# Decoder layer with paged attention, routed low-rank experts and per-slot adapters

A Trainium2 kernel in raw Bass, and a series of changes to it. Each change is traced through the code, then its result is given.

The kernel runs three phases, `project`, `attend` and `finish`, each a block in which every engine has its own instruction stream and counted semaphores order the streams. `project` forms rotated queries and keys and the values and spills them to DRAM, and `attend` works through 512 units, one for each of 64 sequences and 8 key heads, with two halves of `probs`, `scores` and similar buffers in alternation. `finish` takes 16 tiles of 128 tokens through the output projection and three low-rank layers. There the scalar engine's `upper` and the vector engine's `lower` split each chunk of 8 heads into `o_hi[:, c % 2]` and `o_lo[:, c % 2]`, counted by `o_hi_done` and `o_split`. The tensor engine's `fill` slips the next tile's `heads` between the steps of the current tile's `chain`, and `chunk_done` returns a half for rewriting.

## The inputs

The reference program's inputs, by name, type and shape:

~~~text
x: float32 [64, 32, 512]
itok_Bx16_0_63: int32 [64, 16]
itok_B_207_1644: int32 [64]
itok_B_0_7: int32 [64]
itok_B_0_23: int32 [64]
itok_B_4_50: int32 [64]
L0_cond_Wq: float32 [4096, 512]
L0_cond_Wk: float32 [1024, 512]
L0_cond_Wv: float32 [1024, 512]
L0_cond_Wo: float32 [512, 4096]
L0_cond_q_norm_w: float32 [128]
L0_cond_k_norm_w: float32 [128]
L0_cond_k_cache: float32 [64, 32, 8, 128]
L0_cond_v_cache: float32 [64, 32, 8, 128]
L1_cond_W: float32 [512, 512]
L1_cond_Wr: float32 [8, 512]
L1_cond_A: float32 [8, 16, 512]
L1_cond_B: float32 [8, 512, 16]
L2_cond_W: float32 [512, 512]
L2_cond_b: float32 [512]
L2_cond_lora_As: float32 [32, 512, 16]
L2_cond_lora_Bs: float32 [32, 16, 512]
L3_cond_A: float32 [64, 512, 16]
L3_cond_B: float32 [64, 16, 512]
~~~

## The kernel

This version passes the check below. Parts that the changes do not touch are left out, as marked.

~~~python
from contextlib import ExitStack
import concourse.bass as bass
from concourse import mybir
from concourse.alu_op_type import AluOpType as ALU
ACT = mybir.ActivationFunctionType
AX = mybir.AxisListType
F32 = mybir.dt.float32
F32R = mybir.dt.float32r
I32 = mybir.dt.int32
U32 = mybir.dt.uint32
P = 128
B, S, D = 64, 32, 512
DC = D // P
TOK = B * S
TB = P // S
NT = TOK // P
HQ, HK, HD = 32, 8, 128
REP = HQ // HK
NPP, PSIZE, PAGES = 16, 32, 64
L = NPP * PSIZE
KEYS = L + S
KC = L // P
ROWS = REP * S
SLICE = 512
NQ, NK, NV = HQ * HD // SLICE, HK * HD // SLICE, HK * HD // SLICE
NSL = NQ + NK + NV
HS = SLICE // HD
HALF = HD // 2
SCALE = float(HD) ** -0.5
RMS_EPS = 1e-6
NEG = -1e30
OWN_KEY = -3.0e9
E, R1 = 8, 16
LANG_BIAS = 5.0
MOE_SCALING = 2.0
R2, LORA_SCALING = 16, 2.0
R3 = 16
TWO_PI_HI, TWO_PI_MID, TWO_PI_LO = 6.28125, 0.0019350051879882812, 3.0199157663446332e-07
ROUND = 12582912.0
PI_IN = 3.1415925
def at_least(engine, sem, value):
    if not (isinstance(value, int) and value <= 0):
        engine.wait_ge(sem, value)
def decoder(nc, x_t, x_rows, w_qkv, wo_t, q_norm_w, k_norm_w, inv_freq, k_pages, v_rows, block_table, seqlens,
            lang, slot2, slot3, w1_t, wr_a_t, b1_rows, w2_t, bias2, a2_rows, b2_rows, b3_rows, a3_rows, out):
    with ExitStack() as whole:
        def sem(name):
            return whole.enter_context(nc.semaphore(name))
        ident = whole.enter_context(nc.sbuf_tensor("ident", [P, P], F32))
        q_dram = nc.dram_tensor("q_spill", (B, HD, HQ * S), F32, kind="Internal").ap()
        k_dram = nc.dram_tensor("k_spill", (B, HD, HK * S), F32, kind="Internal").ap()
        v_dram = nc.dram_tensor("v_spill", (TOK, HK * HD), F32, kind="Internal").ap()
        o_dram = nc.dram_tensor("o_spill", (B, HD, HQ * S), F32, kind="Internal").ap()
        with ExitStack() as ctx:
            def sb(name, shape, dt=F32):
                return ctx.enter_context(nc.sbuf_tensor(name, shape, dt))
# ... lines 57 to 67 left out
def project(nc, sem, ident, seq_f, pages, page_row, in_page_i, key_index, x_t, w_qkv, q_norm_w, k_norm_w, inv_freq,
            block_table, seqlens, q_dram, k_dram, v_dram):
    MM_BANKS = 4
    QUARTER = 4
    PAIRS = NSL // 2
    PS = 2 * NT
    with ExitStack() as ctx:
        def sb(name, shape, dt=F32):
            return ctx.enter_context(nc.sbuf_tensor(name, shape, dt))
# ... lines 77 to 101 left out
        TRIG = NT * HALF
        def trig_view(ap):
            return ap.rearrange("p (t f) -> p t f", f=HALF)
# ... lines 105 to 110 left out
        acc = [ctx.enter_context(nc.psum_tensor(f"acc{i}", [P, SLICE], F32)) for i in range(MM_BANKS)]
        flip = [ctx.enter_context(nc.psum_tensor(f"flip{i}", [P, SLICE], F32)) for i in range(2)]
# ... lines 113 to 139 left out
        KIND = ["q"] * (NQ // 2) + ["k"] * (NK // 2) + ["v"] * (NV // 2)
        QKS = (NQ + NK) * NT
        def over_pairs(engine, emit):
            emit(0, "q", None)
            with engine.Fori(1, NQ // 2) as p:
                emit(p, "q", "q")
            for p in range(NQ // 2, PAIRS):
                emit(p, KIND[p], KIND[p - 1])
        with nc.Block() as block:
# ... lines 149 to 188 left out
            def _(pool):
# ... lines 190 to 209 left out
                def table(to, trig, w):
                    nc.gpsimd.tensor_mul(to, trig[:, :, :], w.unsqueeze(1).broadcast_to([P, NT, HALF]))\
                        .then_inc(tables_k, 1)
# ... lines 213 to 218 left out
                def emit(p, kind, before):
                    for j in range(PS):
# ... lines 221 to 224 left out
                        if splits and t == 3:
                            pool.wait_ge(w_in[1 - par], 16 * p + 16 if par == 0 else 16 * p + 32)
                            at_least(pool, mm_done, NT * (s - 1))
                        lag = kind if j >= 2 else before
                        if lag in ("q", "k"):
                            m, i = n - 2, j % 2
                            pool.wait_ge(drained, m + 1)
                            at_least(pool, roped_done, m - 1)
                            cr = crossed[lag]
# ... lines 234 to 241 left out
            @block.scalar
            def _(act):
                for q in range(NT // QUARTER):
                    act.wait_ge(x_in[q % 2], 16 * (q // 2 + 1))
                    cols = slice(q * QUARTER * P, (q + 1) * QUARTER * P)
                    nc.scalar.activation(x_hi[:, :, cols], x_raw[:, q % 2], ACT.Copy).then_inc(x_hi_done, 1)
                    if q == 0:
                        act.wait_ge(angles_done, 1)
                        nc.scalar.activation(sin[:, :, :], reduced[:, :, :], ACT.Sin).then_inc(trig_done, 1)
                        nc.scalar.activation(nsin[:, :, :], reduced[:, :, :], ACT.Sin, scale=-1.0).then_inc(trig_done, 1)
                        act.wait_ge(angles_done, 2)
                        nc.scalar.activation(cos[:, :, :], angle[:, :, :], ACT.Sin).then_inc(trig_done, 1)
                def emit(p, kind, before):
                    for j in range(PS):
                        n = p * PS + j
                        lag, i = (kind if j >= 1 else before), (j - 1) % 2
                        if lag in ("q", "k"):
                            act.wait_ge(summed, n)
                            nc.scalar.activation(rms[:, i], sumsq[:, i], ACT.Sqrt, bias=eps[:, 0:1], scale=1.0 / HD)\
                                .then_inc(rooted, 1)
                        if kind != "v":
                            act.wait_ge(mm_done, n + 1)
                            nc.scalar.activation(squares[:, j % 2], acc[j % MM_BANKS][:, :].rearrange(
                                "p (h d) -> p h d", d=HD), ACT.Square).then_inc(squared, 1)
                        if lag in ("q", "k"):
                            act.wait_ge(rstd_done, n)
                            at_least(act, roped_done, n - 2)
                            for h in range(HS):
                                last = nc.scalar.activation(normed[:, i, h],
                                                            acc[(j - 1) % MM_BANKS][:, h * HD:(h + 1) * HD],
                                                            ACT.Copy, scale=rstd[:, i, h:h + 1])
                            last.then_inc(drained, 1)
                        if kind == "v":
                            act.wait_ge(mm_done, n + 1)
                            t = j % NT
                            if t % QUARTER == 0:
                                g = t // QUARTER
                                s = p * 2 + j // NT
                                act.wait_ge(stored[g % 2], 16 * (s * 2 + g // 2))
                            nc.scalar.activation(stage[:, (t // QUARTER) % 2, (t % QUARTER) * SLICE:(t % QUARTER + 1) * SLICE],
                                                 acc[j % MM_BANKS][:, :], ACT.Copy).then_inc(staged_v, 1)
                over_pairs(act, emit)
            @block.vector
            def _(dve):
                steps = [0]
                def link(ins):
                    steps[0] += 1
                    ins.then_inc(table_step, 1)
                    dve.wait_ge(table_step, steps[0])
# ... lines 291 to 317 left out
                for i in range(TB):
                    q = slice(PSIZE * i, PSIZE * (i + 1))
                    nc.vector.tensor_scalar(page_row[q, :].rearrange("p (b c) -> p b c", c=KC),
                                            pages[q, :].rearrange("p (b c i) -> p b c i", c=KC, i=TB)[:, :, :, i],
                                            float(PSIZE), None, ALU.mult)
                def lower(q):
                    dve.wait_ge(x_hi_done, q + 1)
                    cols = slice(q * QUARTER * P, (q + 1) * QUARTER * P)
                    nc.vector.tensor_tensor(x_lo[:, :, cols], x_raw[:, q % 2], x_hi[:, :, cols].bitcast(F32),
                                            ALU.subtract).then_inc(x_split, 1)
# ... lines 328 to 338 left out
                def emit(p, kind, before):
                    if kind == "k":
                        dve.wait_ge(tables_k, 4)
                    for j in range(PS):
# ... lines 343 to 351 left out
                        if lag in ("q", "k"):
# ... lines 353 to 355 left out
                            nc.vector.tensor_tensor(part_s[:, :, :], normed[:, i],
                                                    straight[lag][:, t].unsqueeze(1).broadcast_to([P, HS, HD]),
                                                    ALU.mult).then_inc(straight_done, 1)
                            dve.wait_ge(straight_done, m + 1)
                            dve.wait_ge(crossed_done, m + 1)
# ... lines 361 to 376 left out
            def _(pe):
                pe.wait_ge(ident_done, 2)
                def emit(p, kind, before):
                    for j in range(PS):
                        n = p * PS + j
                        par, t = j // NT, j % NT
                        if t == 0:
                            pe.wait_ge(w_split, DC * (p * 2 + par) + DC)
                        if isinstance(p, int) and p == 0 and par == 0 and t % QUARTER == 0:
                            pe.wait_ge(x_split, t // QUARTER + 1)
                        if kind == "v":
                            if j < MM_BANKS:
                                pe.wait_ge(drained, n - MM_BANKS + 1)
                            else:
                                pe.wait_ge(staged_v, j - MM_BANKS + 1)
                        else:
                            at_least(pe, drained, n - MM_BANKS + 1)
                        bank = acc[j % MM_BANKS][:, :]
                        for c in range(DC):
                            toks = slice(t * P, (t + 1) * P)
                            pe.matmul(bank, x_hi[:, c, toks], w_hi[:, par, c], start=c == 0, stop=False)
                            pe.matmul(bank, x_hi[:, c, toks], w_lo[:, par, c], start=False, stop=False)
                            last = pe.matmul(bank, x_lo[:, c, toks], w_hi[:, par, c], start=False, stop=c == DC - 1)
                        last.then_inc(mm_done, 1)
                        lag = kind if j >= 3 else before
                        if lag in ("q", "k"):
                            m, i = n - 3, (j - 3) % 2
                            pe.wait_ge(roped_done, m + 1)
                            at_least(pe, staged_qk, m - 1)
                            for h in range(HS):
                                last = pe.transpose(flip[i][:, h * P:(h + 1) * P], roped[:, i, h], ident[:, :])
                            last.then_inc(flipped, 1)
                over_pairs(pe, emit)
def attend(nc, sem, ident, seq_f, pages, page_row, in_page_i, key_index, k_pages, v_rows, q_dram, k_dram, v_dram, o_dram):
    UNITS = 2 * HK
    PAIRS = B // 2
    SLOTS = NPP + 1
    CUT = 9 * PSIZE
    BANK = 512
    with ExitStack() as ctx:
        def sb(name, shape, dt=F32):
            return ctx.enter_context(nc.sbuf_tensor(name, shape, dt))
        def ps(name, shape):
            return ctx.enter_context(nc.psum_tensor(name, shape, F32))
# ... lines 421 to 457 left out
        QK_DMAS = 2 + NPP
        def over_pairs(engine, emit, tail=None):
            emit(0, True)
            with engine.Fori(1, PAIRS) as p:
                emit(p, False)
            if tail:
                tail(PAIRS)
        with nc.Block() as block:
            @block.sync
            def _(sp):
                def store(p, par, b):
                    sp.wait_ge(o_out, b * HK + HK)
                    sp.dma_start(o_dram[bass.ds(b, 1)].rearrange("b d n -> (b d) n"),
                                 o_t[:, par].rearrange("p g n -> p (g n)")).then_inc(o_stored[par], 16)
                def emit(p, first):
                    for par in range(2):
                        b = p * 2 + par
                        at_least(sp, scored, (b - 1) * HK)
                        sp.dma_start(q_t[:, par].rearrange("p g n -> p (g n)"),
                                     q_dram[bass.ds(b, 1)].rearrange("b d n -> (b d) n")).then_inc(qk_in[par], 16)
                        sp.dma_start(k_t[:, par, NPP].rearrange("p g n -> p (g n)"),
                                     k_dram[bass.ds(b, 1)].rearrange("b d n -> (b d) n")).then_inc(qk_in[par], 16)
                        _, page = nc.values_load_multi_w_load_instructions(
                            pages[0:1, bass.ds(b * NPP, NPP)], engines=[mybir.EngineType.SP], min_val=0,
                            max_val=PAGES - 1, skip_runtime_bounds_check_because="the table names pages of the cache")
                        for i in range(NPP):
                            sp.dma_start(k_t[:, par, i].rearrange("p g n -> p (g n)"),
                                         k_pages[bass.ds(page[i], 1)].rearrange("b d n -> (b d) n"))\
                                .then_inc(qk_in[par], 16)
                        at_least(sp, summed, (b - 1) * HK)
                        sp.dma_start(v_own[:, par], v_dram[bass.ds(b * S, S), :]).then_inc(v_own_in[par], 16)
                        if not first:
                            store(p, par, b - 2)
                def tail(p):
                    for par in range(2):
                        store(p, par, p * 2 + par - 2)
                    for par in range(2):
                        sp.wait_ge(o_stored[par], 16 * PAIRS)
                over_pairs(sp, emit, tail)
            @block.gpsimd
            def _(pool):
                def emit(p, first):
                    for par in range(2):
                        b = p * 2 + par
                        at_least(pool, summed, (b - 1) * HK)
                        nc.gpsimd.tensor_add(v_row[:, par], page_row[:, bass.ds(b * KC, KC)],
                                             in_page_i[:, :].broadcast_to([P, KC])).then_inc(v_named, 1)
                        at_least(pool, masked_in, b)
                        pool.wait_ge(v_named, b + 1)
                        nc.gpsimd.tensor_sub(past[:, :], key_index[:, :],
                                             seq_f[:, bass.ds(b, 1)].broadcast_to([P, KEYS])).then_inc(past_done, 1)
                        for c in range(KC):
                            pool.indirect_dma_start(
                                out=v_c[:, par, c], out_offset=None, in_=v_rows[:, :],
                                in_offset=bass.IndirectOffsetOnAxis(ap=v_row[:, par, c:c + 1], axis=0))\
                                .then_inc(v_in[par], 16)
                over_pairs(pool, emit)
            @block.scalar
            def _(act):
                def pt_evacuate(n, i):
                    act.wait_ge(turned, n + 1)
                    at_least(act, summed, n - 1)
                    nc.scalar.activation(p_t[:, i, 2:4].rearrange("p c n -> p (c n)"), pt_b[:, 0:2 * ROWS], ACT.Copy)
                    nc.scalar.activation(p_t_own[:, i], pt_b[0:S, 2 * ROWS:3 * ROWS], ACT.Copy).then_inc(pt_b_out, 1)
                def o_evacuate(n, p, j):
                    par, g = (j // HK) % 2, j % HK
                    act.wait_ge(summed, n + 1)
                    if g == 0:
                        at_least(act, o_stored[par], p * 16)
                    nc.scalar.activation(o_t[:, par, g], o_banks[j % 2][:, 0:ROWS], ACT.Copy).then_inc(o_out, 1)
                def emit(p, first):
                    for j in range(UNITS):
                        n = p * UNITS + j
                        if not (first and j < 2):
                            pt_evacuate(n - 2, j % 2)
                        if not (first and j < 3):
                            o_evacuate(n - 3, p if j >= 3 else p - 1, (j - 3) % UNITS)
                        act.wait_ge(masked, n + 1)
                        at_least(act, turned, n - 1)
                        nc.scalar.activation(probs[:, j % 2], scores[:, j % 2], ACT.Exp, scale=-1.0,
                                             bias=neg_max[:, j % 2:j % 2 + 1],
                                             accum_out=row_sum[:, j % 2:j % 2 + 1]).then_inc(weighed, 1)
                def tail(p):
                    n = p * UNITS
                    for j in range(3):
                        if j < 2:
                            pt_evacuate(n + j - 2, j % 2)
                        o_evacuate(n + j - 3, p - 1, (j - 3) % UNITS)
                over_pairs(act, emit, tail)
            @block.vector
            def _(dve):
                def pt_evacuate(n, i):
                    dve.wait_ge(turned, n + 1)
                    at_least(dve, summed, n - 1)
                    nc.vector.tensor_copy(p_t[:, i, 0:2].rearrange("p c n -> p (c n)"), pt_a[:, 0:2 * ROWS])\
                        .then_inc(pt_a_out, 1)
                def invert(n, i):
                    dve.wait_ge(weighed, n + 1)
                    nc.vector.reciprocal(inv_sum[:, i:i + 1], row_sum[:, i:i + 1]).then_inc(inverted, 1)
                def normalise(n, i):
                    nc.vector.tensor_scalar(probs[:, i], probs[:, i], inv_sum[:, i:i + 1], None, ALU.mult)\
                        .then_inc(normed, 1)
                def emit(p, first):
                    for j in range(UNITS):
                        n = p * UNITS + j
                        par, g, i = j // HK, j % HK, j % 2
                        if not (first and j < 2):
                            pt_evacuate(n - 2, i)
                        if g == 0:
                            b = p * 2 + par
                            dve.wait_ge(past_done, b + 1)
                            nc.vector.tensor_scalar(mask[:, par], past[:, :], 0.0, NEG, ALU.is_ge, ALU.mult)\
                                .then_inc(masked_in, 1)
                            dve.wait_ge(masked_in, b + 1)
                        if not (first and j < 1):
                            invert(n - 1, 1 - i)
                            dve.wait_ge(inverted, n)
                            dve.wait_ge(scored, n + 1)
                            normalise(n - 1, 1 - i)
                        else:
                            dve.wait_ge(scored, n + 1)
                        nc.vector.tensor_tensor_reduce(out=scores[:, i], in0=s_run[i], in1=mask[:, par],
                                                       scale=-SCALE, scalar=3.0e38, op0=ALU.add, op1=ALU.min,
                                                       accum_out=neg_max[:, i:i + 1]).then_inc(masked, 1)
                def tail(p):
                    n = p * UNITS
                    pt_evacuate(n - 2, 0)
                    invert(n - 1, 1)
                    dve.wait_ge(inverted, n)
                    normalise(n - 1, 1)
                    pt_evacuate(n - 1, 1)
                over_pairs(dve, emit, tail)
            @block.tensor
            def _(pe):
                def score(n, p, j):
                    par, g, i = j // HK, j % HK, j % 2
                    if g == 0:
                        pe.wait_ge(qk_in[par], 16 * QK_DMAS * (p + 1))
# ... lines 596 to 598 left out
                    pe.matmul(s_banks[i][:, BANK:BANK - CUT + KEYS], q_t[:, par, g], k_t[:, par, CUT // PSIZE:, g],
                              start=True, stop=True).then_inc(scored, 1)
                def weigh_values(n, p, j):
                    par, g, i = (j // HK) % 2, j % HK, j % 2
# ... lines 603 to 614 left out
                def turn(n, i):
# ... lines 616 to 618 left out
                    for c in range(KC):
                        pe.transpose((pt_a, pt_b)[c // 2][:, (c % 2) * ROWS:(c % 2 + 1) * ROWS],
                                     probs[:, i, c * P:(c + 1) * P], ident[:, :])
                    pe.transpose(pt_b[0:S, 2 * ROWS:3 * ROWS], probs[:, i, L:KEYS], ident[:, :]).then_inc(turned, 1)
                def emit(p, first):
                    for j in range(UNITS):
                        n = p * UNITS + j
                        score(n, p, j)
                        if not (first and j < 2):
                            weigh_values(n - 2, p if j >= 2 else p - 1, (j - 2) % UNITS)
                        if not (first and j < 1):
                            turn(n - 1, (j - 1) % 2)
                def tail(p):
                    n = p * UNITS
                    weigh_values(n - 2, p - 1, UNITS - 2)
                    turn(n - 1, 1)
                    weigh_values(n - 1, p - 1, UNITS - 1)
                over_pairs(pe, emit, tail)
def finish(nc, sem, ident, o_dram, x_rows, wo_t, lang, slot2, slot3, w1_t, wr_a_t, b1_rows, w2_t, bias2,
           a2_rows, b2_rows, b3_rows, a3_rows, out):
    CH = 8
    NCH = HQ // CH
    ER = E * R1
    LOWS = TB * R2
    GATE_STEPS = 10
    assert R2 == R3
    with ExitStack() as ctx:
        def sb(name, shape, dt=F32):
            return ctx.enter_context(nc.sbuf_tensor(name, shape, dt))
        def ps(name, shape):
            return ctx.enter_context(nc.psum_tensor(name, shape, F32))
# ... lines 650 to 709 left out
        LAYERS = 3
        WO_PIECE = TB * CH * S // D
        WO_PIECES = HQ // WO_PIECE
        with nc.Block() as block:
            @block.sync
            def _(sp):
                for k in range(WO_PIECES):
# ... lines 717 to 719 left out
                    if k == NCH - 1:
                        for i, ids in enumerate((slot2, slot3)):
                            sp.dma_start(slots[0:1, :, i], ids.rearrange("(o t a) -> o t a", o=1, a=TB)).then_inc(slots_in, 16)
                        for a in range(TB):
                            sp.dma_start(lang_i[S * a:S * (a + 1), :], lang[a::TB].partition_broadcast(S),
                                         allow_slow_non_contiguous=True).then_inc(lang_in, 16)
                    if k == NCH:
                        sp.dma_start(w1[:, :, :], w1_t).then_inc(w_small_in, 16)
# ... lines 728 to 739 left out
                def load_x(t):
                    sp.dma_start(x_in[:, :], x_rows[bass.ds(t * P, P), :]).then_inc(x_rows_in, 16)
                def gather(t, i, wait):
                    rows_d, rows_u = (a2_rows, b3_rows)[i], (b2_rows, a3_rows)[i]
# ... lines 744 to 747 left out
                    if wait:
                        sp.wait_ge(wide_done, (t - 1) * LAYERS + 2 + i)
                    for a in range(TB):
                        sp.dma_start(down[:, a].rearrange("p c r -> p (c r)"),
                                     rows_d[bass.ds(slot[a], 1)].rearrange("s p n -> (s p) n")).then_inc(down_in[i], 16)
                        sp.dma_start(up[R2 * a:R2 * (a + 1), :],
                                     rows_u[bass.ds(slot[a], 1)].rearrange("s r n -> (s r) n")).then_inc(up_in[i], 16)
                def store(t):
                    sp.wait_ge(x4_done, t + 1)
                    sp.dma_start(out[bass.ds(t * P, P), :], x4[:, :]).then_inc(out_stored, 16)
                for c in range(NCH):
                    load_chunk(0, c)
# ... lines 760 to 763 left out
                for c in range(NCH):
                    load_chunk(1, c)
                def follow(t, ahead):
                    sp.wait_ge(x1_done, t + 1)
                    load_x(t + 1)
# ... lines 769 to 782 left out
            @block.gpsimd
            def _(pool):
                nc.gpsimd.iota(expert_i[:, :], [[1, E]], base=0, channel_multiplier=0).then_inc(expert_set, 1)
                for own in (own2, own3):
                    nc.gpsimd.memset(own[:, :, :], 0.0).then_inc(own_set, 1)
                pool.wait_ge(own_set, 2)
                for own, scale in ((own2, LORA_SCALING), (own3, 1.0)):
                    for a in range(TB):
                        nc.gpsimd.memset(own[S * a:S * (a + 1), a, :], scale).then_inc(own_set, 1)
                def add_bias(t):
                    pool.wait_ge(x2_done, t + 1)
                    nc.gpsimd.tensor_add(x2_bias[:, :], x2[:, :], bias[:, :]).then_inc(x2b_done, 1)
                pool.wait_ge(w_small_in, 16 * 5)
                with pool.Fori(0, NT) as t:
                    add_bias(t)
            @block.scalar
            def _(act):
                for k in range(WO_PIECES):
                    act.wait_ge(raw_in[k % NCH], 16 * (k // NCH + 1))
                    nc.scalar.activation(wo_hi[:, k * WO_PIECE:(k + 1) * WO_PIECE, :],
                                         raw[:, k % NCH].rearrange("p (h n) -> p h n", n=D), ACT.Copy).then_inc(wo_hi_done, 1)
                def upper(t, c):
                    k = t * NCH + c
                    act.wait_ge(raw_in[c], 16 * (WO_PIECES // NCH) + 16 * t + 16)
                    at_least(act, chunk_done, k - 1)
                    nc.scalar.activation(o_hi[:, c % 2].rearrange("p h (b s) -> p b h s", s=S),
                                         raw[:, c].rearrange("p (b h s) -> p b h s", b=TB, s=S), ACT.Copy)\
                        .then_inc(o_hi_done, 1)
                def x_turn_out(t, layer):
                    act.wait_ge(x_turned, t * LAYERS + layer + 1)
                    nc.scalar.activation(x_t[:, :, :].rearrange("p c n -> p (c n)"), turn[:, :], ACT.Copy).then_inc(xt_out, 1)
                def low_turn_out(t, layer):
                    rows = ER if layer == 0 else LOWS
                    act.wait_ge(low_turned, t * LAYERS + layer + 1)
                    nc.scalar.activation(low_t[0:rows, :], turn[0:rows, 0:P], ACT.Copy).then_inc(low_out, 1)
                def chain(t, ahead, beyond):
                    if ahead:
                        upper(t + 1, 1)
                    x_turn_out(t, 0)
                    act.wait_ge(gap_done, t + 1)
                    nc.scalar.activation(ratio[:, :], gap[:, :], ACT.Exp).then_inc(ratio_done, 1)
                    low_turn_out(t, 0)
                    if ahead:
                        upper(t + 1, 2)
                    x_turn_out(t, 1)
                    low_turn_out(t, 1)
                    if ahead:
                        upper(t + 1, 3)
                    x_turn_out(t, 2)
                    low_turn_out(t, 2)
                    if beyond:
                        upper(t + 2, 0)
                for c in range(NCH):
                    upper(0, c)
                upper(1, 0)
                with act.Fori(0, NT - 2) as t:
                    chain(t, True, True)
                chain(NT - 2, True, False)
                chain(NT - 1, False, False)
            @block.vector
            def _(dve):
                for k in range(WO_PIECES):
                    dve.wait_ge(wo_hi_done, k + 1)
                    nc.vector.tensor_tensor(wo_lo[:, k * WO_PIECE:(k + 1) * WO_PIECE, :],
                                            raw[:, k % NCH].rearrange("p (h n) -> p h n", n=D),
                                            wo_hi[:, k * WO_PIECE:(k + 1) * WO_PIECE, :].bitcast(F32), ALU.subtract)\
                        .then_inc(wo_split, 1)
                dve.wait_ge(expert_set, 1)
                dve.wait_ge(lang_in, 16 * TB)
                nc.vector.tensor_copy(expert[:, :], expert_i[:, :]).then_inc(lang_set, 1)
                nc.vector.tensor_copy(lang_f[:, :], lang_i[:, :]).then_inc(lang_set, 1)
                dve.wait_ge(lang_set, 2)
                def lower(t, c):
                    k = t * NCH + c
                    dve.wait_ge(o_hi_done, k + 1)
                    nc.vector.tensor_tensor(o_lo[:, c % 2].rearrange("p h (b s) -> p b h s", s=S),
                                            raw[:, c].rearrange("p (b h s) -> p b h s", b=TB, s=S),
                                            o_hi[:, c % 2].bitcast(F32).rearrange("p h (b s) -> p b h s", s=S),
                                            ALU.subtract).then_inc(o_split, 1)
                def chain(t, ahead, beyond):
                    links = [0]
                    def link(ins):
                        links[0] += 1
                        ins.then_inc(gate_step, 1)
                        dve.wait_ge(gate_step, t * GATE_STEPS + links[0])
                    dve.wait_ge(chunk_done, t * NCH + NCH)
                    dve.wait_ge(x_rows_in, t * 16 + 16)
                    nc.vector.tensor_tensor(x1[:, :], proj[:, :], x_in[:, :], ALU.add).then_inc(x1_done, 1)
                    if ahead:
                        lower(t + 1, 1)
                    link(nc.vector.tensor_scalar(lang_bias[:, :], expert[:, :], lang_f[:, bass.ds(t, 1)], LANG_BIAS,
                                                 ALU.is_equal, ALU.mult))
                    dve.wait_ge(slim_done, t * LAYERS + 1)
                    link(nc.vector.tensor_tensor(logits[:, :], slim[:, 0:E], lang_bias[:, :], ALU.add))
                    nc.vector.tensor_reduce(highest[:, :], logits[:, :], AX.X, ALU.max)
                    link(nc.vector.max(top[:, :], logits[:, :]))
                    nc.vector.tensor_tensor(gap[:, :], top[:, 1:2], highest[:, :], ALU.subtract).then_inc(gap_done, 1)
                    link(nc.vector.max_index(top_i[:, :], top[:, :], logits[:, :]))
                    link(nc.vector.tensor_copy(top_f[:, :], top_i[:, :]))
                    dve.wait_ge(ratio_done, t + 1)
                    link(nc.vector.tensor_scalar(denom[:, :], ratio[:, :], 1.0, 1.0 / MOE_SCALING, ALU.add, ALU.mult))
                    link(nc.vector.reciprocal(gate[:, 0:1], denom[:, :]))
                    link(nc.vector.tensor_tensor(gate[:, 1:2], gate[:, 0:1], ratio[:, :], ALU.mult))
                    link(nc.vector.tensor_scalar(gates1[:, :], expert[:, :], top_f[:, 0:1], gate[:, 0:1], ALU.is_equal, ALU.mult))
                    link(nc.vector.tensor_scalar(gates[:, :], expert[:, :], top_f[:, 1:2], gate[:, 1:2], ALU.is_equal, ALU.mult))
                    assert links[0] == GATE_STEPS
                    nc.vector.tensor_tensor(gates[:, :], gates[:, :], gates1[:, :], ALU.add).then_inc(gates_done, 1)
                    dve.wait_ge(gates_done, t + 1)
                    nc.vector.tensor_tensor(low[:, :].rearrange("p (e r) -> p e r", r=R1),
                                            slim[:, E:E + ER].rearrange("p (e r) -> p e r", r=R1),
                                            gates[:, :].unsqueeze(2).broadcast_to([P, E, R1]), ALU.mult).then_inc(low_done, 1)
                    if ahead:
                        lower(t + 1, 2)
                    dve.wait_ge(wide_done, t * LAYERS + 1)
                    nc.vector.tensor_tensor(x2[:, :], wide[:, :], x1[:, :], ALU.add).then_inc(x2_done, 1)
                    dve.wait_ge(slim_done, t * LAYERS + 2)
                    nc.vector.tensor_tensor(low[:, 0:LOWS], slim[:, 0:LOWS], own2[:, :, :].rearrange("p a r -> p (a r)"),
                                            ALU.mult).then_inc(low_done, 1)
                    if ahead:
                        lower(t + 1, 3)
                    dve.wait_ge(wide_done, t * LAYERS + 2)
                    dve.wait_ge(x2b_done, t + 1)
                    nc.vector.tensor_tensor(x3[:, :], wide[:, :], x2_bias[:, :], ALU.add).then_inc(x3_done, 1)
                    dve.wait_ge(slim_done, t * LAYERS + 3)
                    nc.vector.tensor_tensor(low[:, 0:LOWS], slim[:, 0:LOWS], own3[:, :, :].rearrange("p a r -> p (a r)"),
                                            ALU.mult).then_inc(low_done, 1)
                    if beyond:
                        lower(t + 2, 0)
                    dve.wait_ge(wide_done, t * LAYERS + 3)
                    at_least(dve, out_stored, t * 16)
                    nc.vector.tensor_tensor(x4[:, :], wide[:, :], x3[:, :], ALU.add).then_inc(x4_done, 1)
                dve.wait_ge(own_set, 2 + 2 * TB)
                for c in range(NCH):
                    lower(0, c)
                lower(1, 0)
                chain(0, True, True)
                with dve.Fori(1, NT - 2) as t:
                    chain(t, True, True)
                chain(NT - 2, True, False)
                chain(NT - 1, False, False)
            @block.tensor
            def _(pe):
                def heads(t, h0, h1):
                    for h in range(h0, h1):
                        c, k = h // CH, t * NCH + h // CH
                        if h % CH == 0:
                            pe.wait_ge(o_split, k + 1)
                        i = h % CH
                        pe.matmul(proj[:, :], o_hi[:, c % 2, i], wo_hi[:, h], start=h == 0, stop=False)
                        pe.matmul(proj[:, :], o_hi[:, c % 2, i], wo_lo[:, h], start=False, stop=False)
                        last = pe.matmul(proj[:, :], o_lo[:, c % 2, i], wo_hi[:, h], start=False, stop=h == HQ - 1)
                        if i == CH - 1:
                            last.then_inc(chunk_done, 1)
                def chain(t, ahead):
                    at = [0]
                    def fill(n):
                        if ahead:
                            heads(t + 1, at[0], at[0] + n)
                            at[0] += n
                    for layer, (x, done) in enumerate(((x1, x1_done), (x2, x2_done), (x3, x3_done))):
                        pe.wait_ge(done, t + 1)
                        for c in range(DC):
                            last = pe.transpose(turn[:, c * P:(c + 1) * P], x[:, c * P:(c + 1) * P], ident[:, :])
                        last.then_inc(x_turned, 1)
                        fill((3, 2, 2)[layer])
                        pe.wait_ge(xt_out, t * LAYERS + layer + 1)
                        if layer:
                            pe.wait_ge(down_in[layer - 1], (t + 1) * 16 * TB)
                        for c in range(DC):
                            if layer == 0:
                                last = pe.matmul(slim[:, 0:E + ER], x_t[:, c], wr_a[:, c], start=c == 0, stop=c == DC - 1)
                            else:
                                last = pe.matmul(slim[:, 0:LOWS], x_t[:, c], (down2, down3)[layer - 1][:, :, c, :],
                                                 start=c == 0, stop=c == DC - 1)
                        last.then_inc(slim_done, 1)
                        if layer < 2:
                            for c in range(DC):
                                pe.matmul(wide[:, :], x_t[:, c], (w1, w2)[layer][:, c], start=c == 0, stop=False)
                        fill((4, 3, 4)[layer])
                        rows = ER if layer == 0 else LOWS
                        pe.wait_ge(low_done, t * LAYERS + layer + 1)
                        pe.transpose(turn[:, 0:P], low[:, :], ident[:, :]).then_inc(low_turned, 1)
                        fill((3, 3, 3)[layer])
                        pe.wait_ge(low_out, t * LAYERS + layer + 1)
                        if layer:
                            pe.wait_ge(up_in[layer - 1], (t + 1) * 16 * TB)
                        pe.matmul(wide[:, :], low_t[0:rows, :], (b1, up2, up3)[layer][:, :], start=layer == 2, stop=True)\
                            .then_inc(wide_done, 1)
                        fill((2, 2, 1)[layer])
                    assert not ahead or at[0] == HQ
                pe.wait_ge(wo_split, WO_PIECES)
                heads(0, 0, HQ)
                pe.wait_ge(w_small_in, 16 * 5)
                with pe.Fori(0, NT - 1) as t:
                    chain(t, True)
                chain(NT - 1, False)
def kernel(**inputs):
    import numpy as np
    import concourse.bacc as bacc
    from concourse.bass_utils import run_bass_kernel_spmd as run
    a = {k: np.asarray(v) for k, v in inputs.items()}
    def chunked(w):
        return w.T.reshape(DC, P, -1).transpose(1, 0, 2)
    x = a["x"].reshape(TOK, D)
    w = np.concatenate([a["L0_cond_Wq"], a["L0_cond_Wk"], a["L0_cond_Wv"]])
    exponent = np.arange(0, HD, 2, dtype=np.float32) / np.float32(HD)
    arrays = {
        "x_t": chunked(x).reshape(P, DC, 4, TOK // 4).transpose(2, 0, 1, 3),
        "x_rows": x,
        "w_qkv": chunked(w).reshape(P, DC, NSL, SLICE).transpose(2, 0, 1, 3),
        "wo_t": a["L0_cond_Wo"].T.reshape(HQ, HD, D).transpose(1, 0, 2),
        "q_norm_w": a["L0_cond_q_norm_w"],
        "k_norm_w": a["L0_cond_k_norm_w"],
        "inv_freq": (np.float32(1.0) / np.float32(10000.0) ** exponent).astype(np.float32),
        "k_pages": a["L0_cond_k_cache"].transpose(0, 3, 2, 1).reshape(PAGES, HD, HK * PSIZE),
        "v_rows": a["L0_cond_v_cache"].reshape(PAGES * PSIZE, HK * HD),
        "block_table": a["itok_Bx16_0_63"].reshape(B * NPP),
        "seqlens": a["itok_B_207_1644"],
        "lang": a["itok_B_0_7"],
        "slot2": a["itok_B_0_23"],
        "slot3": a["itok_B_4_50"],
        "w1_t": chunked(a["L1_cond_W"]),
        "wr_a_t": chunked(np.concatenate([a["L1_cond_Wr"], a["L1_cond_A"].reshape(E * R1, D)])),
        "b1_rows": a["L1_cond_B"].transpose(0, 2, 1).reshape(E * R1, D),
        "w2_t": chunked(a["L2_cond_W"]),
        "bias2": a["L2_cond_b"],
        "a2_rows": a["L2_cond_lora_As"].reshape(-1, DC, P, R2).transpose(0, 2, 1, 3).reshape(-1, P, DC * R2),
        "b2_rows": a["L2_cond_lora_Bs"],
        "b3_rows": a["L3_cond_B"].reshape(-1, R3, DC, P).transpose(0, 3, 2, 1).reshape(-1, P, DC * R3),
        "a3_rows": a["L3_cond_A"].transpose(0, 2, 1),
    }
    arrays = {k: np.ascontiguousarray(v) for k, v in arrays.items()}
    nc = bacc.Bacc("TRN2", target_bir_lowering=False, num_devices=1)
    args = [nc.dram_tensor(f"in_{k}", v.shape, mybir.dt.from_np(v.dtype), kind="ExternalInput").ap()
            for k, v in arrays.items()]
    out = nc.dram_tensor("out_x", (TOK, D), F32, kind="ExternalOutput").ap()
    decoder(nc, *args, out)
    r = run(nc, [{f"in_{k}": v for k, v in arrays.items()}], core_ids=[0])
    return r.results[0]["out_x"].reshape(B, S, D)
~~~

## The check

Each version is built for the chip and then run in the instruction-level simulator with its race detector on. The run must end, and the outputs must be finite and agree with the reference within bounds. A version can fail by a data race (a PSUM bank conflict among them), a semaphore race, a deadlock, NaN or inf, wrong values, a read of memory that it has not written, or a refusal by the build. The simulator fills memory that was never written with NaN and refuses most reads of bytes that still belong to an earlier tile.

## Change 1, to the kernel above

~~~diff
--- before.py
+++ after.py
@@ -555,6 +555,7 @@
                     dve.wait_ge(weighed, n + 1)
                     nc.vector.reciprocal(inv_sum[:, i:i + 1], row_sum[:, i:i + 1]).then_inc(inverted, 1)
                 def normalise(n, i):
+                    dve.wait_ge(inverted, n + 1)
                     nc.vector.tensor_scalar(probs[:, i], probs[:, i], inv_sum[:, i:i + 1], None, ALU.mult)\
                         .then_inc(normed, 1)
                 def emit(p, first):
@@ -583,7 +584,6 @@
                     n = p * UNITS
                     pt_evacuate(n - 2, 0)
                     invert(n - 1, 1)
-                    dve.wait_ge(inverted, n)
                     normalise(n - 1, 1)
                     pt_evacuate(n - 1, 1)
                 over_pairs(dve, emit, tail)
@@ -815,30 +815,28 @@
                     rows = ER if layer == 0 else LOWS
                     act.wait_ge(low_turned, t * LAYERS + layer + 1)
                     nc.scalar.activation(low_t[0:rows, :], turn[0:rows, 0:P], ACT.Copy).then_inc(low_out, 1)
-                def chain(t, ahead, beyond):
+                def chain(t, ahead):
+                    x_turn_out(t, 0)
                     if ahead:
-                        upper(t + 1, 1)
-                    x_turn_out(t, 0)
+                        upper(t + 1, 0)
                     act.wait_ge(gap_done, t + 1)
                     nc.scalar.activation(ratio[:, :], gap[:, :], ACT.Exp).then_inc(ratio_done, 1)
                     low_turn_out(t, 0)
                     if ahead:
+                        upper(t + 1, 1)
+                    x_turn_out(t, 1)
+                    if ahead:
                         upper(t + 1, 2)
-                    x_turn_out(t, 1)
                     low_turn_out(t, 1)
+                    x_turn_out(t, 2)
                     if ahead:
                         upper(t + 1, 3)
-                    x_turn_out(t, 2)
                     low_turn_out(t, 2)
-                    if beyond:
-                        upper(t + 2, 0)
                 for c in range(NCH):
                     upper(0, c)
-                upper(1, 0)
-                with act.Fori(0, NT - 2) as t:
-                    chain(t, True, True)
-                chain(NT - 2, True, False)
-                chain(NT - 1, False, False)
+                with act.Fori(0, NT - 1) as t:
+                    chain(t, True)
+                chain(NT - 1, False)
             @block.vector
             def _(dve):
                 for k in range(WO_PIECES):
@@ -859,7 +857,7 @@
                                             raw[:, c].rearrange("p (b h s) -> p b h s", b=TB, s=S),
                                             o_hi[:, c % 2].bitcast(F32).rearrange("p h (b s) -> p b h s", s=S),
                                             ALU.subtract).then_inc(o_split, 1)
-                def chain(t, ahead, beyond):
+                def chain(t, ahead):
                     links = [0]
                     def link(ins):
                         links[0] += 1
@@ -869,7 +867,7 @@
                     dve.wait_ge(x_rows_in, t * 16 + 16)
                     nc.vector.tensor_tensor(x1[:, :], proj[:, :], x_in[:, :], ALU.add).then_inc(x1_done, 1)
                     if ahead:
-                        lower(t + 1, 1)
+                        lower(t + 1, 0)
                     link(nc.vector.tensor_scalar(lang_bias[:, :], expert[:, :], lang_f[:, bass.ds(t, 1)], LANG_BIAS,
                                                  ALU.is_equal, ALU.mult))
                     dve.wait_ge(slim_done, t * LAYERS + 1)
@@ -892,34 +890,32 @@
                                             slim[:, E:E + ER].rearrange("p (e r) -> p e r", r=R1),
                                             gates[:, :].unsqueeze(2).broadcast_to([P, E, R1]), ALU.mult).then_inc(low_done, 1)
                     if ahead:
-                        lower(t + 1, 2)
+                        lower(t + 1, 1)
                     dve.wait_ge(wide_done, t * LAYERS + 1)
                     nc.vector.tensor_tensor(x2[:, :], wide[:, :], x1[:, :], ALU.add).then_inc(x2_done, 1)
+                    if ahead:
+                        lower(t + 1, 2)
                     dve.wait_ge(slim_done, t * LAYERS + 2)
                     nc.vector.tensor_tensor(low[:, 0:LOWS], slim[:, 0:LOWS], own2[:, :, :].rearrange("p a r -> p (a r)"),
                                             ALU.mult).then_inc(low_done, 1)
-                    if ahead:
-                        lower(t + 1, 3)
                     dve.wait_ge(wide_done, t * LAYERS + 2)
                     dve.wait_ge(x2b_done, t + 1)
                     nc.vector.tensor_tensor(x3[:, :], wide[:, :], x2_bias[:, :], ALU.add).then_inc(x3_done, 1)
+                    if ahead:
+                        lower(t + 1, 3)
                     dve.wait_ge(slim_done, t * LAYERS + 3)
                     nc.vector.tensor_tensor(low[:, 0:LOWS], slim[:, 0:LOWS], own3[:, :, :].rearrange("p a r -> p (a r)"),
                                             ALU.mult).then_inc(low_done, 1)
-                    if beyond:
-                        lower(t + 2, 0)
                     dve.wait_ge(wide_done, t * LAYERS + 3)
                     at_least(dve, out_stored, t * 16)
                     nc.vector.tensor_tensor(x4[:, :], wide[:, :], x3[:, :], ALU.add).then_inc(x4_done, 1)
                 dve.wait_ge(own_set, 2 + 2 * TB)
                 for c in range(NCH):
                     lower(0, c)
-                lower(1, 0)
-                chain(0, True, True)
-                with dve.Fori(1, NT - 2) as t:
-                    chain(t, True, True)
-                chain(NT - 2, True, False)
-                chain(NT - 1, False, False)
+                chain(0, True)
+                with dve.Fori(1, NT - 1) as t:
+                    chain(t, True)
+                chain(NT - 1, False)
             @block.tensor
             def _(pe):
                 def heads(t, h0, h1):
@@ -941,6 +937,7 @@
                             at[0] += n
                     for layer, (x, done) in enumerate(((x1, x1_done), (x2, x2_done), (x3, x3_done))):
                         pe.wait_ge(done, t + 1)
+                        at_least(pe, low_out, t * LAYERS + layer)
                         for c in range(DC):
                             last = pe.transpose(turn[:, c * P:(c + 1) * P], x[:, c * P:(c + 1) * P], ident[:, :])
                         last.then_inc(x_turned, 1)
@@ -973,7 +970,8 @@
                 pe.wait_ge(wo_split, WO_PIECES)
                 heads(0, 0, HQ)
                 pe.wait_ge(w_small_in, 16 * 5)
-                with pe.Fori(0, NT - 1) as t:
+                chain(0, True)
+                with pe.Fori(1, NT - 1) as t:
                     chain(t, True)
                 chain(NT - 1, False)
 def kernel(**inputs):
~~~

The change moves the tail's `inverted` wait into `normalise`, starts each tile's `upper` and `lower` calls one tile later for chunk 0, adds a `low_out` wait before the transposes into `turn`, and peels the first `chain` on the tensor engine. Two things are to be checked: whether `heads` gets every `o_split` count without a circular wait, and whether `o_hi` and `o_lo` halves are rewritten only after `chunk_done`.

In `chain(t)` the `fill` sizes are 3, 4, 3, 2, then 2, 3, 3, 2, then 2, 4, 3, 1. Chunks 0 to 3 of tile t+1 start at heads 0, 8, 16 and 24 and need `o_split` 4t+5 to 4t+8. The `lower` calls follow `x1`, the first `low`, `x2` and `x3`, each produced ahead of its head. The `upper` calls follow `x_turn_out(t, 0)`, `low_turn_out(t, 0)`, `x_turn_out(t, 1)` and `x_turn_out(t, 2)`, whose transposes are also issued ahead of those heads. Their `chunk_done` bounds are 4t+3 to 4t+6: tile t meets two, heads 7 and 15 the others, both earlier in the tensor queue. No wait closes a circle.

Chunk k rewrites the half of chunk k-2. `upper` first runs `at_least(act, chunk_done, k - 1)`, and `lower` waits for `o_hi_done` k+1, so `o_lo` inherits that order. The increment rides a chunk's last matmul, and matmuls complete in program order (the Trainium skill, "TensorE: Matmul & The Clock Gate"). Both halves are free when rewritten, and all three engines handle 4 + 15×4 = 64 chunks.

Verdict: it passes the check.

Result: the version passed the check.

## Change 2, on top of change 1

~~~diff
--- before.py
+++ after.py
@@ -570,16 +570,14 @@
                             nc.vector.tensor_scalar(mask[:, par], past[:, :], 0.0, NEG, ALU.is_ge, ALU.mult)\
                                 .then_inc(masked_in, 1)
                             dve.wait_ge(masked_in, b + 1)
+                        dve.wait_ge(scored, n + 1)
                         if not (first and j < 1):
                             invert(n - 1, 1 - i)
-                            dve.wait_ge(inverted, n)
-                            dve.wait_ge(scored, n + 1)
-                            normalise(n - 1, 1 - i)
-                        else:
-                            dve.wait_ge(scored, n + 1)
                         nc.vector.tensor_tensor_reduce(out=scores[:, i], in0=s_run[i], in1=mask[:, par],
                                                        scale=-SCALE, scalar=3.0e38, op0=ALU.add, op1=ALU.min,
                                                        accum_out=neg_max[:, i:i + 1]).then_inc(masked, 1)
+                        if not (first and j < 1):
+                            normalise(n - 1, 1 - i)
                 def tail(p):
                     n = p * UNITS
                     pt_evacuate(n - 2, 0)
@@ -890,14 +888,14 @@
                                             slim[:, E:E + ER].rearrange("p (e r) -> p e r", r=R1),
                                             gates[:, :].unsqueeze(2).broadcast_to([P, E, R1]), ALU.mult).then_inc(low_done, 1)
                     if ahead:
-                        lower(t + 1, 1)
+                        lower(t + 1, 2)
                     dve.wait_ge(wide_done, t * LAYERS + 1)
                     nc.vector.tensor_tensor(x2[:, :], wide[:, :], x1[:, :], ALU.add).then_inc(x2_done, 1)
-                    if ahead:
-                        lower(t + 1, 2)
                     dve.wait_ge(slim_done, t * LAYERS + 2)
                     nc.vector.tensor_tensor(low[:, 0:LOWS], slim[:, 0:LOWS], own2[:, :, :].rearrange("p a r -> p (a r)"),
                                             ALU.mult).then_inc(low_done, 1)
+                    if ahead:
+                        lower(t + 1, 3)
                     dve.wait_ge(wide_done, t * LAYERS + 2)
                     dve.wait_ge(x2b_done, t + 1)
                     nc.vector.tensor_tensor(x3[:, :], wide[:, :], x2_bias[:, :], ALU.add).then_inc(x3_done, 1)
~~~

The change places `normalise` after the masked reduction in `attend`, and in `finish` alters which chunks the vector engine passes to `lower`, and where. Two things are to be checked: whether `probs` is normalised after `inv_sum` is written and before `turn` reads it, and whether the `lower` calls cover each chunk in an order that `o_hi_done` and `x2_done` allow.

`normalise(n - 1, 1 - i)` itself waits for `inverted` n, which `invert(n - 1, 1 - i)` raises, and still adds one to `normed` per unit in unit order. The reduction now ahead of it needs `scored` n+1, and `score(n, p, j)` precedes `turn(n - 1, (j - 1) % 2)` on the tensor engine. The attention part closes no circle.

In `finish`, four `lower(0, c)` calls and `lower(1, 0)` bring `o_split` to 5. After the first `low_done`, the vector engine's next call is `lower(t + 1, 2)` at t = 0, which waits for `o_hi_done` 7. The scalar engine stops at 6: `upper(1, 2)` stands behind `x_turn_out(0, 1)`, which needs `x_turned` 2. The tensor engine raises that in layer 1, after `x2_done` 1, but already in layer 0 head 8 waits for `o_split` 6. Only the vector engine can raise `o_split` or `x2_done`, and both lie behind its `o_hi_done` wait.

A second fault is that `lower(t + 1, 1)` is gone and `lower(t + 1, 3)` stands twice, so `o_lo` never gets chunk 1 of a tile after the first; the circle stops the engines before that chunk is multiplied.

Verdict: it deadlocks.

Result: the version deadlocked.

~~~text
DeadlockException: Deadlock detected!
simulate(): machine quiescent with 39 timeline(s) still parked — deadlock:
  core 0 I-8162: parked on SemWait { wait: SyncWait { sync_type: semaphore, id: 168, ant_name: Some("x2_done"), wait_mode: sem_ge_reg, wait_value: None, wait_reg: Some("Pool_tmp_8159") }, receive_overhead_ns: 35 }
  core 0 I-8163: parked on DeviceAcquire { device: Engine { engine: Pool, component: WAIT_STAGE }, role: OTHER, parts: DeviceParts { mask: 65535, mode: 0 } }
  core 0 I-8243: parked on SemWait { wait: SyncWait { sync_type: semaphore, id: 172, ant_name: Some("x_turned"), wait_mode: sem_ge_reg, wait_value: None, wait_reg: Some("Activation_tmp_8240") }, receive_overhead_ns: 8 }
[cut]
~~~

## Change 3, on top of change 1

~~~diff
--- before.py
+++ after.py
@@ -570,16 +570,14 @@
                             nc.vector.tensor_scalar(mask[:, par], past[:, :], 0.0, NEG, ALU.is_ge, ALU.mult)\
                                 .then_inc(masked_in, 1)
                             dve.wait_ge(masked_in, b + 1)
+                        dve.wait_ge(scored, n + 1)
                         if not (first and j < 1):
                             invert(n - 1, 1 - i)
-                            dve.wait_ge(inverted, n)
-                            dve.wait_ge(scored, n + 1)
-                            normalise(n - 1, 1 - i)
-                        else:
-                            dve.wait_ge(scored, n + 1)
                         nc.vector.tensor_tensor_reduce(out=scores[:, i], in0=s_run[i], in1=mask[:, par],
                                                        scale=-SCALE, scalar=3.0e38, op0=ALU.add, op1=ALU.min,
                                                        accum_out=neg_max[:, i:i + 1]).then_inc(masked, 1)
+                        if not (first and j < 1):
+                            normalise(n - 1, 1 - i)
                 def tail(p):
                     n = p * UNITS
                     pt_evacuate(n - 2, 0)
@@ -970,8 +968,7 @@
                 pe.wait_ge(wo_split, WO_PIECES)
                 heads(0, 0, HQ)
                 pe.wait_ge(w_small_in, 16 * 5)
-                chain(0, True)
-                with pe.Fori(1, NT - 1) as t:
+                with pe.Fori(0, NT - 1) as t:
                     chain(t, True)
                 chain(NT - 1, False)
 def kernel(**inputs):
~~~

The change waits for `scored` before `invert`, places `normalise` after the masked reduction in `attend`, and returns the first tile's `chain` on the tensor engine to its `Fori` loop. Two things are to be checked: whether `at_least(pe, low_out, ...)` is valid and satisfied when the loop's `t` is 0, and whether `normalise` finishes each `probs` half before `turn` reads it.

`at_least` skips a wait only for an `int` at or below 0. Inside `pe.Fori(0, NT - 1)` the value `t * LAYERS + layer` comes from the loop index, so the wait is issued, and trip 0 asks `low_out` for 0, 1 and 2. A count is at least 0 from the start. Counts 1 and 2 come from `low_turn_out`, and the tensor engine has already required each through `pe.wait_ge(low_out, t * LAYERS + layer + 1)` in the layer before. No trip is held, and 15 trips plus `chain(NT - 1, False)` cover 16 tiles.

`normalise(n - 1, 1 - i)` waits for `inverted` n and raises `normed` on completion, once per unit in order: 511 times in `emit` and once in `tail`. `normed` n therefore still means that unit n-1's half is finished. The engine gets there: the earlier `scored` n+1 wait depends on `score(n, p, j)`, ahead of which stand `turn` up to unit n-2, normalised one vector step earlier, and `weigh_values` up to unit n-3, whose `pt_evacuate` calls also come earlier. `ACT.Exp` rewrites a half only after `at_least(act, turned, n - 1)`.

Verdict: it passes the check.

Result: the version passed the check.
